# A change to a kernel

A Trainium2 kernel in Tile for eight cores. Each change is traced through the code before it is run; then its result is given, and at the end why.

## The inputs

From the reference program:

~~~python
kernel_name = 'mk_cond_resid_d2_seqx_r4_fb6a28'
~~~

The reference program's inputs, by name, type and shape, before any split over the cores:

~~~text
x: bfloat16 [4, 512, 256]
cond_1024: bfloat16 [4, 256]
L0_cond_w_q: bfloat16 [256, 256]
L0_cond_b_q: bfloat16 [256]
L0_cond_w_k: bfloat16 [256, 256]
L0_cond_b_k: bfloat16 [256]
L0_cond_w_v: bfloat16 [256, 256]
L0_cond_b_v: bfloat16 [256]
L0_cond_w_o: bfloat16 [256, 256]
L0_cond_b_o: bfloat16 [256]
L0_cond_w_f1: bfloat16 [256, 1024]
L0_cond_b_f1: bfloat16 [1024]
L0_cond_w_f2: bfloat16 [1024, 256]
L0_cond_b_f2: bfloat16 [256]
L0_cond_w_ada: bfloat16 [256, 1536]
L0_cond_b_ada: bfloat16 [1536]
L1_cond_Wx: bfloat16 [256, 1024]
L1_cond_Wh: bfloat16 [256, 1024]
L1_cond_b: bfloat16 [1024]
~~~

## The kernel

This version passes the check below.

~~~python
import math
import concourse.bass as bass
from concourse import mybir
AF = mybir.ActivationFunctionType
ALU = mybir.AluOpType
AX = mybir.AxisListType
F32 = mybir.dt.float32
BF = mybir.dt.bfloat16
N_ITER = 10
LAG = 3
NCH = 4
def _beta(a, b):
    return math.exp(math.lgamma(a) + math.lgamma(b) - math.lgamma(a + b))
RATIO = _beta(8.0, 0.5) / _beta(128.0, 0.5)
EPS = 1e-7
MAXT = 1.0 - 1e-05
CLIP = 0.5 * math.log((1.0 + MAXT) / (1.0 - MAXT))
def input_shard_spec():
    b = ("core_a", "core_b")
    return {"x": (b, None, None), "cond_1024": (b, None)}
def kernel(tc, ins, outs):
    nc = tc.nc
    V, A, P, G = nc.vector, nc.scalar, nc.tensor, nc.gpsimd
    out = outs[0]
    pid = nc.partition_id()
    par = nc.s_assert_within(pid % 2, 0, 1) if hasattr(nc, "s_assert_within") else pid % 2
    import contextlib
    es = contextlib.ExitStack()
    es2 = contextlib.ExitStack()
    sb = es.enter_context(tc.sbuf_pool(name="sb", bufs=1))
    def T(shape, dt, name):
        return sb.tile(shape, dt, name=name)
    nc.scalar.preload_act_table_set("natural_log_exp_and_others")
    xb = T([128, 4, 256], BF, "xb")
    x_own = ins["x"][0, bass.ds(par * 256, 256), :].rearrange("(j p) d -> p j d", p=128)
    x_oth = ins["x"][0, bass.ds((1 - par) * 256, 256), :].rearrange("(j p) d -> p j d", p=128)
    condT = T([128, 2], BF, "condT")
    w_ada = T([128, 2, 1536], BF, "w_ada")
    b_ada = T([1, 1536], BF, "b_ada")
    wqkv = T([128, 2, 768], BF, "wqkv")
    bqkv = T([1, 768], BF, "bqkv")
    wo = T([128, 2, 256], BF, "wo")
    bo = T([1, 256], BF, "bo")
    wf1 = T([128, 2, 1024], BF, "wf1")
    bf1 = T([1, 1024], BF, "bf1")
    wf2 = T([128, 8, 256], BF, "wf2")
    bf2 = T([1, 256], BF, "bf2")
    wx = T([128, 2, 1024], BF, "wx")
    bx = T([1, 1024], BF, "bx")
    wh = T([128, 2, 1024], BF, "wh")
    def kview(name):
        return ins[name].rearrange("(k p) n -> p k n", p=128)
    def row(name):
        return ins[name].rearrange("(o n) -> o n", o=1)
    nc.sync.dma_start(out=xb[:, 0:2, :], in_=x_own)
    nc.scalar.dma_start(out=xb[:, 2:4, :], in_=x_oth)
    with nc.allow_non_contiguous_dma(reason="small transposed vector"):
        nc.scalar.dma_start(out=condT[:], in_=ins["cond_1024"].rearrange("o (k p) -> p (o k)", p=128))
    nc.scalar.dma_start(out=b_ada[:], in_=row("L0_cond_b_ada"))
    nc.sync.dma_start(out=w_ada[:, :, 0:512], in_=kview("L0_cond_w_ada")[:, :, 0:512])
    for n, nm in enumerate(["q", "k", "v"]):
        nc.sync.dma_start(out=wqkv[:, :, n * 256:(n + 1) * 256], in_=kview("L0_cond_w_" + nm))
    for n, nm in enumerate(["q", "k", "v"]):
        nc.sync.dma_start(out=bqkv[:, n * 256:(n + 1) * 256], in_=row("L0_cond_b_" + nm))
    nc.sync.dma_start(out=w_ada[:, :, 512:1536], in_=kview("L0_cond_w_ada")[:, :, 512:1536])
    for dst, nm in ((bo, "L0_cond_b_o"), (bf2, "L0_cond_b_f2"), (bf1, "L0_cond_b_f1"), (bx, "L1_cond_b")):
        nc.sync.dma_start(out=dst[:], in_=row(nm))
    for dst, nm in ((wo, "L0_cond_w_o"), (wf1, "L0_cond_w_f1"), (wf2, "L0_cond_w_f2"), (wx, "L1_cond_Wx"), (wh, "L1_cond_Wh")):
        nc.sync.dma_start(out=dst[:], in_=kview(nm))
    ident = T([128, 128], BF, "ident")
    ones = T([128, 256], BF, "ones")
    tiny = T([128, 1], F32, "tiny")
    lfloor = T([128, 1], F32, "lfloor")
    V.memset(ones[:], 1.0)
    G.memset(tiny[:], EPS * EPS)
    G.memset(lfloor[:], 2.0 * math.log(EPS))
    G.memset(ident[:], 1.0)
    G.affine_select(out=ident[:], in_=ident[:], pattern=[[1, 128]], base=0, channel_multiplier=-1,
                    compare_op=ALU.is_equal, fill=0.0)
    pads = [T([128, 16, 32], BF, f"pad{i}") for i in range(6)]
    vaug = [T([128, 16, 17], BF, f"vaug{t}") for t in range(4)]
    for i in (0, 2, 1, 3, 4, 5):
        G.memset(pads[i][:], 0.0)
    for i in range(2, 6):
        G.memset(pads[i][:, :, 16:17], 1.0)
    for t in range(4):
        G.memset(vaug[t][:, :, 16:17], 1.0)
    cnt = [0]
    ET = mybir.EngineType
    def small(n, nm="s"):
        cnt[0] += 1
        return T([128, n], F32, f"{nm}{cnt[0]}")
    def act(o, i, f, **kw):
        return A.activation(o, i, f, **kw)
    def inv_norm(S, n, scale):
        r = small(n, "iv")
        act(r[:], S, AF.Ln, bias=tiny[:], scale=scale)
        act(r[:], r[:], AF.Exp, scale=-0.5)
        return r
    def clip_scale(S, n):
        r = inv_norm(S, n, 1.0 / (CLIP * CLIP))
        V.tensor_scalar(out=r[:], in0=r[:], scalar1=1.0, scalar2=None, op0=ALU.min)
        return r
    junk = T([128, 2048], BF, "junk")
    jk = [0]
    def sumsq(src, dst, w=256):
        o = 256 * (jk[0] % 8)
        jk[0] += 1
        act(junk[:, o:o + w], src, AF.Square, accum_out=dst)
    def log_layernorm_y(Sx, mean, var, n):
        L, nn, l1, l2 = small(n, "L"), small(n, "n"), small(n, "la"), small(n, "lb")
        act(L[:], Sx, AF.Ln, bias=tiny[:])
        yield
        act(nn[:], L[:], AF.Exp, scale=0.5)
        yield
        V.tensor_scalar(out=nn[:], in0=nn[:], scalar1=EPS, scalar2=MAXT, op0=ALU.max, op1=ALU.min)
        yield
        act(l1[:], nn[:], AF.Ln, bias=1.0)
        yield
        act(l2[:], nn[:], AF.Ln, bias=1.0, scale=-1.0)
        yield
        V.tensor_tensor(out=l1[:], in0=l1[:], in1=l2[:], op=ALU.subtract)
        yield
        V.reciprocal(l1[:], l1[:])
        yield
        w, rs = small(n, "w"), small(n, "rs")
        V.scalar_tensor_tensor(out=w[:], in0=l1[:], scalar=4e-6, in1=l1[:], op0=ALU.mult, op1=ALU.mult)
        yield
        V.scalar_tensor_tensor(out=w[:], in0=Sx, scalar=EPS * EPS, in1=w[:], op0=ALU.max, op1=ALU.mult)
        yield
        V.tensor_tensor(out=w[:], in0=w[:], in1=var, op=ALU.add)
        yield
        act(w[:], w[:], AF.Ln)
        yield
        act(rs[:], w[:], AF.Exp, scale=-0.5)
        yield
        return rs
    def run(gen):
        while True:
            try:
                next(gen)
            except StopIteration as e:
                return e.value
    def log_layernorm(*a):
        return run(log_layernorm_y(*a))
    x1f = [T([128, 256], F32, f"x1f{t}") for t in range(2)]
    x1T = [T([128, 2, 128], BF, f"x1T{t}") for t in range(2)]
    Sx = T([128, 4], F32, "Sx")
    adaB = [T([128, 2, 256], BF, f"ada{n}") for n in range(3)]
    condB = T([128, 2, 128], BF, "condB")
    boB, bf2B = T([128, 256], BF, "boB"), T([128, 256], BF, "bf2B")
    xg0 = [T([128, 256], F32, f"xg0{t}") for t in range(2)]
    with tc.psum_pool(name="pa", bufs=1) as pa:
        def ada(n):
            ps = pa.tile([128, 2, 256], F32, name="ada_ps", tag="qk", bufs=4)
            pf = ps[:].rearrange("p a b -> p (a b)")
            for k in range(2):
                P.matmul(pf, condB[:, k, :], w_ada[:, k, n * 512:(n + 1) * 512], start=(k == 0), stop=False)
            P.matmul(pf, ones[0:1, 0:128], b_ada[0:1, n * 512:(n + 1) * 512], start=False, stop=True)
            for j in range(2):
                A.add(adaB[n][:, j, :], ps[:, j, :], 1.0) if (n, j) in ((0, 1), (2, 0)) else A.copy(adaB[n][:, j, :], ps[:, j, :])
        mv = T([128, 4, 2], F32, "mv0")
        V.tensor_copy(condB[:], condT[:].unsqueeze(2).to_broadcast([128, 2, 128]))
        for t in range(4):
            sumsq(xb[:, t, :], Sx[:, t:t + 1])
        for t in range(4):
            st = small(6, "bn")
            V.bn_stats(out=st[:], in_=xb[:, t, :])
            V.bn_aggr(out=mv[:, t, :], in_=st[:])
        rs = log_layernorm(Sx[:], mv[:, :, 0], mv[:, :, 1], 4)
        ada(0)
        u = [T([128, 256], BF, f"u{t}") for t in range(4)]
        xm = [T([128, 256], BF, f"xm{t}") for t in range(4)]
        xmT = [T([128, 2, 128], BF, f"xmT{t}") for t in range(4)]
        kT = T([128, 4, 4, 128], BF, "kT")
        qT = T([128, 2, 4, 128], BF, "qT")
        Su = [small(2, "Su") for _ in range(2)]
        for t in range(4):
            V.scalar_tensor_tensor(out=u[t][:], in0=xb[:, t, :], scalar=mv[:, t, 0:1], in1=adaB[0][:, 1, :],
                                   op0=ALU.subtract, op1=ALU.mult)
        for t in range(4):
            V.scalar_tensor_tensor(out=u[t][:], in0=u[t][:], scalar=rs[:, t:t + 1], in1=adaB[0][:, 0, :],
                                   op0=ALU.mult, op1=ALU.add)
            sumsq(u[t][:], Su[t // 2][:, t % 2:t % 2 + 1])
            if t % 2:
                cs = clip_scale(Su[t // 2][:], 2)
                for j in (t - 1, t):
                    V.tensor_scalar(out=xm[j][:], in0=u[j][:], scalar1=cs[:, j % 2:j % 2 + 1], scalar2=None, op0=ALU.mult)
        qks = []
        for t in range(4):
            lo = 0 if t < 2 else 256
            qk = pa.tile([128, 512], F32, name="qk_ps", tag="qk", bufs=4)
            qks.append(qk)
            P.matmul(qk[:, lo:512], ones[0:1, 0:128], bqkv[0:1, lo:512], start=True, stop=False)
            pt = pa.tile([128, 2, 128], BF, name="xT_ps", tag="tp", bufs=2)
            for k in range(2):
                P.transpose(pt[:, k, :], xm[t][:, k * 128:(k + 1) * 128], ident[:])
            A.copy(xmT[t][:], pt[:])
            for k in range(2):
                P.matmul(qk[:, lo:512], xmT[t][:, k, :], wqkv[:, k, lo:512], start=False, stop=(k == 1))
        def head_factors(srcs, w, name):
            nh = w // 16
            N = nh * len(srcs)
            g = N // 16
            sh = small(N + g, "sh")
            for j, src in enumerate(srcs):
                sq = sb.tile([128, 512], F32, name="sq", tag="sq", bufs=3)
                act(sq[:, 0:w], src, AF.Square)
                V.tensor_reduce(out=sh[:, j * nh:(j + 1) * nh], in_=sq[:, 0:w].rearrange("p (h d) -> p h d", d=16), axis=AX.X, op=ALU.add)
            V.tensor_reduce(out=sh[:, N:N + g], in_=sh[:, 0:N].rearrange("p (g h) -> p g h", h=16), axis=AX.X, op=ALU.add)
            r = inv_norm(sh[:], N + g, 1.0 / (CLIP * CLIP))
            V.tensor_scalar(out=r[:, N:N + g], in0=r[:, N:N + g], scalar1=1.0, scalar2=RATIO, op0=ALU.min, op1=ALU.mult)
            fh = small(N, "fh")
            V.tensor_tensor(out=fh[:].rearrange("p (g h) -> p g h", h=16), in0=r[:, 0:N].rearrange("p (g h) -> p g h", h=16),
                            in1=r[:, N:N + g].unsqueeze(2).to_broadcast([128, g, 16]), op=ALU.min)
            return fh
        def scaled(dst, src, f):
            V.tensor_tensor(out=dst, in0=src.rearrange("p (h d) -> p h d", d=16), in1=f.unsqueeze(2).to_broadcast([128, 16, 16]), op=ALU.mult)
        def pad_T(pad, dst):
            pt = pa.tile([128, 4, 128], BF, name="qT_ps", tag="tp", bufs=2)
            for g in range(4):
                P.transpose(pt[:, g, :], pad[:, g * 4:(g + 1) * 4, :].rearrange("p h d -> p (h d)"), ident[:])
            A.copy(dst, pt[:])
        for t in range(2):
            f = head_factors([qks[t][:]], 512, "qk")
            scaled(pads[t][:, :, 0:16], qks[t][:, 0:256], f[:, 0:16])
            scaled(pads[2 + t][:, :, 0:16], qks[t][:, 256:512], f[:, 16:32])
            pad_T(pads[t], qT[:, t])
            pad_T(pads[2 + t], kT[:, :, t, :])
        f = head_factors([qks[2][:, 256:512], qks[3][:, 256:512]], 256, "k")
        for t in (2, 3):
            scaled(pads[2 + t][:, :, 0:16], qks[t][:, 256:512], f[:, (t - 2) * 16:(t - 1) * 16])
            pad_T(pads[2 + t], kT[:, :, t, :])
        for pr in range(2):
            vp = pa.tile([128, 2, 256], F32, name="v_ps", tag="v", bufs=2)
            for j in range(2):
                P.matmul(vp[:, j, :], ones[0:1, 0:128], bqkv[0:1, 512:768], start=True, stop=False)
                for k in range(2):
                    P.matmul(vp[:, j, :], xmT[2 * pr + j][:, k, :], wqkv[:, k, 512:768], start=False, stop=(k == 1))
            fv = head_factors([vp[:].rearrange("p a b -> p (a b)")], 512, "v")
            for j in range(2):
                scaled(vaug[2 * pr + j][:, :, 0:16], vp[:, j, :], fv[:, 16 * j:16 * j + 16])
        ada(1)
        ada(2)
        ps = pa.tile([128, 2, 256], F32, name="ada_ps", tag="qk", bufs=4)
        for j, (brow, dst) in enumerate(((bo, boB), (bf2, bf2B))):
            P.matmul(ps[:, j, :], ones[0:1, 0:128], brow[:], start=True, stop=True)
            A.copy(dst[:], ps[:, j, :])
        for t in range(2):
            G.tensor_tensor(out=xg0[t][:], in0=xb[:, t, :], in1=adaB[1][:, 0, :], op=ALU.mult)
    qTa = [[T([128, 128], BF, f"qTa{t}{g}") for g in range(4)] for t in range(2)]
    osb = [T([128, 16, 17], F32, f"osb{t}") for t in range(2)]
    def mobius(t, lin, pre, biasB, gB, xgv, xbase, S_base, dst, add=None):
        ol, go, xa = [T([128, 256], F32, f"{nm}{cnt[0]}_{t}") for nm in ("ol", "go", "xal")]
        jk2 = T([128, 256], F32, f"jk2_{cnt[0]}_{t}")
        S, xg, om, Sh = small(2, "S"), small(1, "xg"), small(1, "om"), small(1, "Sh")
        V.tensor_scalar(out=om[:], in0=S_base, scalar1=-1.0, scalar2=1.0, op0=ALU.mult, op1=ALU.add)
        yield
        V.scalar_tensor_tensor(out=ol[:], in0=lin, scalar=pre, in1=biasB, op0=ALU.mult, op1=ALU.add)
        yield
        sumsq(ol[:], S[:, 0:1])
        yield
        V.tensor_tensor(out=go[:], in0=ol[:], in1=gB, op=ALU.mult)
        yield
        sumsq(go[:], S[:, 1:2])
        yield
        V.scalar_tensor_tensor(out=jk2[:], in0=ol[:], scalar=1.0, in1=xgv, op0=ALU.mult, op1=ALU.mult, accum_out=xg[:])
        yield
        L, d, n2, W = small(2, "L"), small(1, "d"), small(1, "n2"), small(1, "W")
        act(L[:], S[:], AF.Ln, bias=tiny[:])
        yield
        V.tensor_scalar(out=d[:], in0=L[:, 0:1], scalar1=-2.0 * math.log(CLIP), scalar2=0.0, op0=ALU.add, op1=ALU.max)
        yield
        V.scalar_tensor_tensor(out=n2[:], in0=L[:, 1:2], scalar=d[:], in1=lfloor[:], op0=ALU.subtract, op1=ALU.max)
        yield
        V.tensor_tensor(out=d[:], in0=d[:], in1=n2[:], op=ALU.add)
        yield
        na, e, th, ty, rc = small(1, "na"), small(1, "e"), small(1, "th"), small(1, "ty"), small(1, "rc")
        act(na[:], n2[:], AF.Exp, scale=0.5)
        yield
        act(e[:], na[:], AF.Exp, scale=-2.0)
        yield
        act(W[:], d[:], AF.Exp, scale=-0.5)
        yield
        V.tensor_scalar(out=rc[:], in0=e[:], scalar1=1.0, scalar2=None, op0=ALU.add)
        yield
        V.tensor_scalar(out=th[:], in0=e[:], scalar1=-1.0, scalar2=1.0, op0=ALU.mult, op1=ALU.add)
        yield
        V.reciprocal(rc[:], rc[:])
        yield
        V.tensor_tensor(out=th[:], in0=th[:], in1=rc[:], op=ALU.mult)
        yield
        A1, y2h, den = small(1, "A1"), small(1, "y2h"), small(1, "den")
        V.tensor_tensor(out=ty[:], in0=th[:], in1=W[:], op=ALU.mult)
        yield
        V.scalar_tensor_tensor(out=y2h[:], in0=th[:], scalar=0.5, in1=th[:], op0=ALU.mult, op1=ALU.mult)
        yield
        V.tensor_scalar(out=A1[:], in0=xg[:], scalar1=ty[:], scalar2=0.5, op0=ALU.mult, op1=ALU.add)
        yield
        V.scalar_tensor_tensor(out=den[:], in0=y2h[:], scalar=S_base, in1=A1[:], op0=ALU.mult, op1=ALU.add)
        yield
        V.tensor_scalar(out=den[:], in0=den[:], scalar1=0.5 * EPS, scalar2=None, op0=ALU.max)
        yield
        V.reciprocal(den[:], den[:])
        yield
        al, be = small(1, "al"), small(1, "be")
        V.scalar_tensor_tensor(out=al[:], in0=A1[:], scalar=y2h[:], in1=den[:], op0=ALU.add, op1=ALU.mult)
        yield
        V.scalar_tensor_tensor(out=be[:], in0=ty[:], scalar=om[:], in1=den[:], op0=ALU.mult, op1=ALU.mult)
        yield
        V.tensor_scalar(out=be[:], in0=be[:], scalar1=0.5, scalar2=None, op0=ALU.mult)
        yield
        if add is None:
            act(xa[:], xbase, AF.Identity, scale=al[:])
            yield
        else:
            V.scalar_tensor_tensor(out=xa[:], in0=xbase, scalar=al[:], in1=add, op0=ALU.mult, op1=ALU.add)
            yield
        V.scalar_tensor_tensor(out=dst, in0=go[:], scalar=be[:], in1=xa[:], op0=ALU.mult, op1=ALU.add)
        yield
    def transposed(pool, src, dst, eng=None):
        pt = pool.tile([128, 2, 128], BF, name="t_ps", tag="tp", bufs=1)
        for k in range(2):
            P.transpose(pt[:, k, :], src[:, k * 128:(k + 1) * 128], ident[:])
        (eng or A.copy)(dst[:], pt[:])
    def clip_scale_y(S, n):
        r = inv_norm(S, n, 1.0 / (CLIP * CLIP))
        yield
        V.tensor_scalar(out=r[:], in0=r[:], scalar1=1.0, scalar2=None, op0=ALU.min)
        yield
        return r
    def post(t, pool, mtag, nb):
        def mt(shape, nm):
            return pool.tile(shape, F32, name=nm, tag=mtag, bufs=nb)
        o = osb[t]
        ro, ro2, red, F = small(16, "ro"), small(16, "ro2"), small(16, "red"), small(16, "F")
        sqo = T([128, 16, 16], F32, f"sqo{t}")
        V.reciprocal(ro[:], o[:, :, 16])
        yield
        act(sqo[:], o[:, :, 0:16], AF.Square)
        yield
        V.tensor_tensor(out=ro2[:], in0=ro[:], in1=ro[:], op=ALU.mult)
        yield
        V.tensor_reduce(out=red[:], in_=sqo[:], axis=AX.X, op=ALU.add)
        yield
        V.tensor_tensor(out=ro2[:], in0=red[:], in1=ro2[:], op=ALU.mult)
        yield
        r = inv_norm(ro2[:], 16, (RATIO / CLIP) ** 2)
        yield
        V.scalar_tensor_tensor(out=F[:], in0=r[:], scalar=1.0 / RATIO, in1=ro[:], op0=ALU.min, op1=ALU.mult)
        yield
        tb = T([128, 16, 16], BF, f"tb{t}")
        V.tensor_tensor(out=tb[:], in0=o[:, :, 0:16], in1=F[:].unsqueeze(2).to_broadcast([128, 16, 16]), op=ALU.mult)
        yield
        tT = T([128, 2, 128], BF, f"tT{t}")
        transposed(pool, tb[:].rearrange("p h d -> p (h d)"), tT)
        yield
        F2, St, jj = small(16, "F2"), small(1, "St"), small(16, "jj")
        V.tensor_tensor(out=F2[:], in0=F[:], in1=F[:], op=ALU.mult)
        yield
        V.scalar_tensor_tensor(out=jj[:], in0=F2[:], scalar=1.0, in1=red[:], op0=ALU.mult, op1=ALU.mult, accum_out=St[:])
        yield
        cst = yield from clip_scale_y(St[:], 1)
        ol = mt([128, 256], "ol_ps")
        for k in range(2):
            P.matmul(ol[:], tT[:, k, :], wo[:, k, :], start=(k == 0), stop=(k == 1))
        xa = T([128, 256], F32, f"xa{t}")
        yield from mobius(t, ol[:], cst[:], boB[:], adaB[1][:, 0, :], xg0[t][:], xb[:, t, :], Sx[:, t:t + 1], xa[:])
        st, mv2, y = small(6, "bn"), small(2, "mv"), T([128, 256], F32, f"y{t}")
        V.bn_stats(out=st[:], in_=xa[:])
        yield
        Sa = small(1, "Sa")
        sumsq(xa[:], Sa[:])
        yield
        V.bn_aggr(out=mv2[:], in_=st[:])
        yield
        V.scalar_tensor_tensor(out=y[:], in0=xa[:], scalar=mv2[:, 0:1], in1=adaB[2][:, 0, :], op0=ALU.subtract, op1=ALU.mult)
        yield
        xg1 = T([128, 256], F32, f"xg1{t}")
        G.tensor_tensor(out=xg1[:], in0=xa[:], in1=adaB[2][:, 1, :], op=ALU.mult)
        yield
        rs2 = yield from log_layernorm_y(Sa[:], mv2[:, 0:1], mv2[:, 1:2], 1)
        Su2, ub = small(1, "Su"), T([128, 256], BF, f"ub{t}")
        V.scalar_tensor_tensor(out=y[:], in0=y[:], scalar=rs2[:], in1=adaB[1][:, 1, :], op0=ALU.mult, op1=ALU.add)
        yield
        sumsq(y[:], Su2[:])
        yield
        cs2 = yield from clip_scale_y(Su2[:], 1)
        V.tensor_scalar(out=ub[:], in0=y[:], scalar1=cs2[:], scalar2=None, op0=ALU.mult)
        yield
        uT = T([128, 2, 128], BF, f"uT{t}")
        transposed(pool, ub, uT)
        yield
        f1T = [T([128, 4, 128], BF, f"f1T{t}{j}") for j in range(2)]
        sqf = [T([128, 4, 128], BF, f"sqf{t}{j}") for j in range(2)]
        for j in range(2):
            fp = mt([128, 4, 128], "f1_ps")
            for c in range(4):
                c0 = (4 * j + c) * 128
                for k in range(2):
                    P.matmul(fp[:, c, :], wf1[:, k, c0:c0 + 128], uT[:, k, :], start=(k == 0), stop=False)
                P.matmul(fp[:, c, :], bf1[0:1, c0:c0 + 128], ones[0:1, 0:128], start=False, stop=True)
            V.tensor_copy(f1T[j][:], fp[:])
            yield
            act(sqf[j][:], fp[:], AF.Square)
            yield
        nrm = pool.tile([128, 1], F32, name="nrm_ps", tag="tp", bufs=1)
        f2 = mt([128, 256], "f2_ps")
        for c in range(8):
            P.matmul(nrm[:], sqf[c // 4][:, c % 4, :], ones[:, 0:1], start=(c == 0), stop=(c == 7))
        for c in range(8):
            P.matmul(f2[:], f1T[c // 4][:, c % 4, :], wf2[:, c, :], start=(c == 0), stop=(c == 7))
        cf = yield from clip_scale_y(nrm[:], 1)
        yield from mobius(t, f2[:], cf[:], bf2B[:], adaB[2][:, 1, :], xg1[:], xa[:], Sa[:], x1f[t][:], add=xb[:, t, :])
        x1b = T([128, 256], BF, f"x1b{t}")
        V.tensor_copy(x1b[:], x1f[t][:])
        yield
        transposed(pool, x1b, x1T[t], V.tensor_copy)
        yield
    with tc.psum_pool(name="pb", bufs=1) as pb, tc.manual_schedule(engines={ET.PE, ET.Activation, ET.DVE}):
        ops = [None, None]
        sts, pTs = {}, {}
        NH = 32
        def hd(k):
            return k // 16, (k % 16) // 4, k % 4
        def score_max(k):
            t, g, h = hd(k)
            s = pb.tile([128, 512], F32, name="s_ps", tag="s", bufs=3)
            P.matmul(s[:], qT[32 * h:32 * h + 32, t, g, :], kT[32 * h:32 * h + 32, g, :, :].rearrange("p a b -> p (a b)"),
                     start=True, stop=True)
            V.tensor_reduce(out=pads[t][:, 4 * g + h, 16:17], in_=s[:], axis=AX.X, op=ALU.max, negate=True)
        def aug(t, g):
            pt = pb.tile([128, 128], BF, name="qTa_ps", tag="tp", bufs=1)
            P.transpose(pt[:], pads[t][:, g * 4:(g + 1) * 4, :].rearrange("p h d -> p (h d)"), ident[:])
            A.copy(qTa[t][g][:], pt[:])
        def probs(k):
            t, g, h = hd(k)
            st = pb.tile([128, 4, 128], F32, name="st_ps", tag="st", bufs=2)
            for kt in range(4):
                P.matmul(st[:, kt, :], kT[32 * h:32 * h + 32, g, kt, :], qTa[t][g][32 * h:32 * h + 32, :], start=True, stop=True)
            pTs[k] = sb.tile([128, 4, 128], BF, name="pT", tag="pT", bufs=4)
            act(pTs[k][:], st[:], AF.Exp, scale=0.25)
        def weighted(k):
            t, g, h = hd(k)
            if k % 16 == 0:
                ops[t] = pb.tile([128, 16, 17], F32, name="o_ps", tag="o", bufs=1)
            for kt in range(4):
                P.matmul(ops[t][:, k % 16, :], pTs[k][:, kt, :], vaug[kt][:, k % 16, :], start=(kt == 0), stop=(kt == 3))
            if k % 16 == 15:
                A.copy(osb[t][:], ops[t][:])
        posts = []
        for k in range(NH + 8):
            if k < NH:
                score_max(k)
            if k >= 4 and k % 4 == 0 and k <= NH:
                aug(*hd(k - 4)[:2])
            if 6 <= k < NH + 6:
                probs(k - 6)
            if k >= 8:
                weighted(k - 8)
            if k == 24:
                posts.append(post(0, pb, "m", 1))
            if posts:
                next(posts[0])
                if k >= NH:
                    next(posts[0])
        posts.append(post(1, pb, "s", 3))
        while posts:
            for p in list(posts):
                try:
                    next(p)
                except StopIteration:
                    posts.remove(p)
    n = 256 // NCH
    W = n + 1
    ev = T([128, 8, 512], BF, "ev")
    with tc.psum_pool(name="pd", bufs=1) as pd:
        gates = [0, 1, 3, 2]
        acc = [[pd.tile([128, 2, 2, n], F32, name=f"acc{c}{b}") for b in range(2)] for c in range(NCH)]
        HD = [T([128, 257, 2], BF, f"HD{p}") for p in range(2)]
        Hb = [[T([128, n, 2], BF, f"H{p}{c}") for c in range(NCH)] for p in range(2)]
        Hf = T([128, 256, 2], BF, "Hf")
        IF = [T([128, 2, 2, W], BF, f"IF{c}") for c in range(NCH)]
        D1 = [T([128, 2, W], BF, f"D1{c}") for c in range(NCH)]
        C = [T([128, 2, W], F32, f"C{c}") for c in range(NCH)]
        GG = [T([128, 2, n], BF, f"GG{c}") for c in range(NCH)]
        OO = [T([128, n, 2], BF, f"OO{c}") for c in range(NCH)]
        TC = [T([128, n, 2], BF, f"TC{c}") for c in range(NCH)]
        for c in range(NCH):
            G.memset(IF[c][:], 0.0)
            G.memset(D1[c][:], 0.0)
        EV = [T([128, 9, 4], F32, f"EV{k}") for k in range(N_ITER - LAG + 1)]
        SD = [T([128, 4], F32, f"SD{k}") for k in range(N_ITER)]
        G.memset(EV[0][:], 0.0)
        for k in range(N_ITER - LAG + 1):
            if k:
                G.memset(EV[k][:, 8, 2:4], 0.0)
            G.tensor_copy(EV[k][:, 8, 0:2], condT[:])
        gpid = nc.gpsimd.partition_id()
        gpar = gpid % 2
        idx = nc.s_assert_within(nc.gpsimd.snap(8 + gpar * (gpid - 9)), 0, 8)
        def bnd(k, lo):
            return EV[k][:, bass.ds(idx, 1), lo:lo + 2].rearrange("p o c -> p (o c)")
        def hview(c, p, last):
            return Hf[:, c * n:(c + 1) * n, :] if last else Hb[p][c][:]
        def gate_mms(c, w, rhs, ncol, start):
            for b in range(2):
                first = start
                for gi in range(2):
                    for hf in range(2):
                        c0 = gates[2 * b + gi] * 256 + hf * 128
                        for k in range(2):
                            P.matmul(acc[c][b][:, gi, hf, 0:ncol], w[:, k, c0:c0 + 128], rhs(k), start=first, stop=False,
                                     skip_group_check=True)
                            first = False
                        if start:
                            P.matmul(acc[c][b][:, gi, hf, :], bx[0:1, c0:c0 + 128], ones[0:1, 0:n], start=False, stop=False,
                                     skip_group_check=True)
        NX = N_ITER - LAG
        cc = es2.enter_context(tc.collective(replica_groups=[list(range(8))], shared_outs=[EV[k + 1][:, 0:8, :] for k in range(NX)] + [ev[:]],
                                             sems=NX + 1))
        with tc.manual_schedule(engines={ET.Pool, ET.PE, ET.Activation, ET.DVE}):
            G.tensor_copy(HD[0][:, 0, :], bnd(0, 0))
            G.tensor_copy(D1[0][:, :, 0], bnd(0, 2))
            incs = {}
            NS = N_ITER * NCH
            cur = 0
            for s in range(N_ITER * NCH + 2):
                it, c = divmod(s, NCH)
                live = it < N_ITER
                pit, pcn = divmod(s - 1, NCH)
                if live:
                    if it == 0:
                        gate_mms(c, wx, lambda k: x1T[c * n // 128][:, k, (c * n) % 128:(c * n) % 128 + n], n, True)
                        if c == 0:
                            gate_mms(c, wh, lambda k: HD[0][:, 0:1, k], 1, False)
                    else:
                        gate_mms(c, wh, lambda k: HD[it % 2][:, c * n:(c + 1) * n, k], n, False)
                    if c:
                        G.tensor_copy(D1[c][:, :, 0], C[c - 1][:, :, W - 1])
                    act(IF[c][:, :, :, 1:W], acc[c][0][:], AF.Sigmoid)
                    act(GG[c][:], acc[c][1][:, 0], AF.Tanh)
                if 1 <= s <= NS:
                    act(TC[pcn][:].rearrange("p n h -> p h n"), C[pcn][:, :, 1:W], AF.Tanh)
                if live:
                    act(OO[c][:].rearrange("p n h -> p h n"), acc[c][1][:, 1], AF.Sigmoid)
                    V.tensor_tensor(out=D1[c][:, :, 1:W], in0=IF[c][:, 0, :, 1:W], in1=GG[c][:], op=ALU.mult)
                if s >= 2:
                    qit, qc = divmod(s - 2, NCH)
                    if qit < N_ITER - 1:
                        hd = HD[(qit + 1) % 2][:, qc * n + 1:(qc + 1) * n + 1, :]
                        hv = hview(qc, qit % 2, False)
                        if qit == 0:
                            V.tensor_copy(hd, hv)
                        else:
                            V.tensor_tensor(out=hd, in0=hv, in1=hview(qc, 1 - qit % 2, False), op=ALU.subtract)
                if live:
                    V.tensor_tensor_scan(C[c][:].rearrange("p a b -> p (a b)"), IF[c][:, 1].rearrange("p a b -> p (a b)"),
                                         D1[c][:].rearrange("p a b -> p (a b)"), initial=0.0, op0=ALU.mult, op1=ALU.add)
                if 1 <= s <= NS:
                    V.tensor_tensor(out=hview(pcn, pit % 2, pit == N_ITER - 1), in0=OO[pcn][:], in1=TC[pcn][:], op=ALU.mult)
                if live and c == 1 and 1 <= it <= NX:
                    j = it - 1
                    G.tensor_copy(SD[j][:, 0:2], Hb[j % 2][NCH - 1][:, n - 1, :])
                    G.tensor_copy(SD[j][:, 2:4], C[NCH - 1][:, :, W - 1])
                    incs[j] = cc.remote_dma_broadcast_einops(EV[it][:, 0:8, :], SD[j][:], remote_sem=cc.sems[j], repeat="R p f -> S p R f")
                if live and c == 2 and it + 1 < N_ITER:
                    src = max(it + 2 - LAG, 0)
                    hb = HD[(it + 1) % 2][:, 0, :]
                    if src != cur:
                        cc.wait_inc(cc.sems[src - 1], incs[src - 1], acquire=[EV[src][:, 0:8, :]])
                        G.tensor_tensor(out=hb, in0=bnd(src, 0), in1=bnd(cur, 0), op=ALU.subtract)
                        G.tensor_copy(D1[0][:, :, 0], bnd(src, 2))
                        cur = src
                    else:
                        G.memset(hb, 0.0)
    with tc.psum_pool(name="pe", bufs=1) as pd:
        ob = T([128, 2, 256], BF, "ob")
        for c in range(2):
            pt = pd.tile([128, 2, 128], BF, name="h_ps", tag="h", bufs=2)
            for hf in range(2):
                P.transpose(pt[:, hf, :], Hf[:, c * 128:(c + 1) * 128, hf], ident[:])
            V.tensor_tensor(out=ob[:, c, :], in0=pt[:].rearrange("p a b -> p (a b)"), in1=x1f[c][:], op=ALU.add)
        inc = cc.remote_dma_broadcast_einops(ev[:], ob[:].rearrange("p a b -> p (a b)"), remote_sem=cc.sems[NX], repeat="R p f -> S p R f")
        cc.wait_inc(cc.sems[NX], inc, acquire=[ev[:]])
        es2.close()
        nc.sync.dma_start(out=out.rearrange("b (h j p) d -> p (b h) j d", h=2, p=128),
                          in_=ev[:].rearrange("p r (j d) -> p r j d", j=2))
    es.close()
~~~

## The check

Each version is built for the chip and then run in the instruction-level simulator with its race detector on. The run must end, and the outputs must be finite and agree with the reference within bounds. A version can fail by a data race, a semaphore race, a deadlock, NaN or inf, wrong values, a read of memory that it has not written, or a refusal by the build. The simulator fills memory that was never written with NaN and refuses most reads of bytes that still belong to an earlier tile. Tile gives a tile its slot at its first write; tiles of one tag take their slots in the order in which the code first writes them, while other ready work may be reordered; a deadlock over slots is found when the kernel is built.

## Change 1, to the kernel above

~~~diff
--- before.py
+++ after.py
@@ -42,11 +42,11 @@
     wo = T([128, 2, 256], BF, "wo")
     bo = T([1, 256], BF, "bo")
     wf1 = T([128, 2, 1024], BF, "wf1")
-    bf1 = T([1, 1024], BF, "bf1")
+    bf1 = [T([4, 128], BF, f"bf1{j}") for j in range(2)]
     wf2 = T([128, 8, 256], BF, "wf2")
     bf2 = T([1, 256], BF, "bf2")
     wx = T([128, 2, 1024], BF, "wx")
-    bx = T([1, 1024], BF, "bx")
+    bx = [T([4, 128], BF, f"bx{j}") for j in range(2)]
     wh = T([128, 2, 1024], BF, "wh")
     def kview(name):
         return ins[name].rearrange("(k p) n -> p k n", p=128)
@@ -63,8 +63,11 @@
     for n, nm in enumerate(["q", "k", "v"]):
         nc.sync.dma_start(out=bqkv[:, n * 256:(n + 1) * 256], in_=row("L0_cond_b_" + nm))
     nc.sync.dma_start(out=w_ada[:, :, 512:1536], in_=kview("L0_cond_w_ada")[:, :, 512:1536])
-    for dst, nm in ((bo, "L0_cond_b_o"), (bf2, "L0_cond_b_f2"), (bf1, "L0_cond_b_f1"), (bx, "L1_cond_b")):
+    for dst, nm in ((bo, "L0_cond_b_o"), (bf2, "L0_cond_b_f2")):
         nc.sync.dma_start(out=dst[:], in_=row(nm))
+    for dst, nm in ((bf1, "L0_cond_b_f1"), (bx, "L1_cond_b")):
+        for j in range(2):
+            nc.sync.dma_start(out=dst[j][:], in_=ins[nm].rearrange("(b r p) -> b r p", b=2, p=128)[j])
     for dst, nm in ((wo, "L0_cond_w_o"), (wf1, "L0_cond_w_f1"), (wf2, "L0_cond_w_f2"), (wx, "L1_cond_Wx"), (wh, "L1_cond_Wh")):
         nc.sync.dma_start(out=dst[:], in_=kview(nm))
     ident = T([128, 128], BF, "ident")
@@ -77,6 +80,12 @@
     G.memset(ident[:], 1.0)
     G.affine_select(out=ident[:], in_=ident[:], pattern=[[1, 128]], base=0, channel_multiplier=-1,
                     compare_op=ALU.is_equal, fill=0.0)
+    block = {}
+    for w in (128, 64):
+        bl = block[w] = T([4, 4 * w], BF, f"block{w}")
+        G.memset(bl[:], 1.0)
+        G.affine_select(out=bl[:], in_=bl[:], pattern=[[1, 4 * w]], base=0, channel_multiplier=-w, compare_op=ALU.is_ge, fill=0.0)
+        G.affine_select(out=bl[:], in_=bl[:], pattern=[[-1, 4 * w]], base=w - 1, channel_multiplier=w, compare_op=ALU.is_ge, fill=0.0)
     pads = [T([128, 16, 32], BF, f"pad{i}") for i in range(6)]
     vaug = [T([128, 16, 17], BF, f"vaug{t}") for t in range(4)]
     for i in (0, 2, 1, 3, 4, 5):
@@ -389,17 +398,21 @@
         V.tensor_scalar(out=ub[:], in0=y[:], scalar1=cs2[:], scalar2=None, op0=ALU.mult)
         yield
         uT = T([128, 2, 128], BF, f"uT{t}")
+        def f1_bias(j):
+            fp = mt([128, 4, 128], "f1_ps")
+            P.matmul(fp[:].rearrange("p a b -> p (a b)"), bf1[j][:], block[128][:], start=True, stop=False, skip_group_check=True)
+            return fp
+        fps = [f1_bias(j) for j in range(min(nb, 2))]
         transposed(pool, ub, uT)
         yield
         f1T = [T([128, 4, 128], BF, f"f1T{t}{j}") for j in range(2)]
         sqf = [T([128, 4, 128], BF, f"sqf{t}{j}") for j in range(2)]
         for j in range(2):
-            fp = mt([128, 4, 128], "f1_ps")
+            fp = fps[j] if j < len(fps) else f1_bias(j)
             for c in range(4):
                 c0 = (4 * j + c) * 128
                 for k in range(2):
-                    P.matmul(fp[:, c, :], wf1[:, k, c0:c0 + 128], uT[:, k, :], start=(k == 0), stop=False)
-                P.matmul(fp[:, c, :], bf1[0:1, c0:c0 + 128], ones[0:1, 0:128], start=False, stop=True)
+                    P.matmul(fp[:, c, :], wf1[:, k, c0:c0 + 128], uT[:, k, :], start=False, stop=(k == 1), skip_group_check=True)
             V.tensor_copy(f1T[j][:], fp[:])
             yield
             act(sqf[j][:], fp[:], AF.Square)
@@ -417,7 +430,8 @@
         yield
         transposed(pool, x1b, x1T[t], V.tensor_copy)
         yield
-    with tc.psum_pool(name="pb", bufs=1) as pb, tc.manual_schedule(engines={ET.PE, ET.Activation, ET.DVE}):
+    pb = es.enter_context(tc.psum_pool(name="pb", bufs=1))
+    with tc.manual_schedule(engines={ET.PE, ET.Activation, ET.DVE}):
         ops = [None, None]
         sts, pTs = {}, {}
         NH = 32
@@ -443,11 +457,11 @@
         def weighted(k):
             t, g, h = hd(k)
             if k % 16 == 0:
-                ops[t] = pb.tile([128, 16, 17], F32, name="o_ps", tag="o", bufs=1)
+                ops[t] = pb.tile([128, 512], F32, name="o_ps", tag="o", bufs=1)[:, 0:272].rearrange("p (h d) -> p h d", d=17)
             for kt in range(4):
                 P.matmul(ops[t][:, k % 16, :], pTs[k][:, kt, :], vaug[kt][:, k % 16, :], start=(kt == 0), stop=(kt == 3))
             if k % 16 == 15:
-                A.copy(osb[t][:], ops[t][:])
+                A.copy(osb[t][:], ops[t])
         posts = []
         for k in range(NH + 8):
             if k < NH:
@@ -464,19 +478,37 @@
                 next(posts[0])
                 if k >= NH:
                     next(posts[0])
-        posts.append(post(1, pb, "s", 3))
+        posts.append(post(1, pb, "st", 2))
+        n = 256 // NCH
+        accb = [pb.tile([128, 512], F32, name=f"acc{c}", tag="s" if c < 3 else "o", bufs=3 if c < 3 else 1) for c in range(NCH)]
+        acc = [[accb[c][:, 256 * b:256 * b + 256].rearrange("p (g h n) -> p g h n", g=2, h=2) for b in range(2)] for c in range(NCH)]
+        for c in range(NCH):
+            for b in range(2):
+                P.matmul(acc[c][b].rearrange("p g h n -> p (g h n)"), bx[b][:], block[64][:], start=(b == 0), stop=False,
+                         skip_group_check=True)
+        def gate_mms(c, w, rhs, ncol):
+            for b in range(2):
+                for gi in range(2):
+                    for hf in range(2):
+                        c0 = (2 * b + gi) * 256 + hf * 128
+                        for k in range(2):
+                            P.matmul(acc[c][b][:, gi, hf, 0:ncol], w[:, k, c0:c0 + 128], rhs(k), start=False, stop=False,
+                                     skip_group_check=True)
+        def xw(t):
+            for c in range(t * NCH // 2, (t + 1) * NCH // 2):
+                gate_mms(c, wx, lambda k: x1T[t][:, k, (c * n) % 128:(c * n) % 128 + n], n)
+        done = 0
         while posts:
             for p in list(posts):
                 try:
                     next(p)
                 except StopIteration:
                     posts.remove(p)
-    n = 256 // NCH
+                    xw(done)
+                    done += 1
     W = n + 1
     ev = T([128, 8, 512], BF, "ev")
-    with tc.psum_pool(name="pd", bufs=1) as pd:
-        gates = [0, 1, 3, 2]
-        acc = [[pd.tile([128, 2, 2, n], F32, name=f"acc{c}{b}") for b in range(2)] for c in range(NCH)]
+    if True:
         HD = [T([128, 257, 2], BF, f"HD{p}") for p in range(2)]
         Hb = [[T([128, n, 2], BF, f"H{p}{c}") for c in range(NCH)] for p in range(2)]
         Hf = T([128, 256, 2], BF, "Hf")
@@ -503,19 +535,6 @@
             return EV[k][:, bass.ds(idx, 1), lo:lo + 2].rearrange("p o c -> p (o c)")
         def hview(c, p, last):
             return Hf[:, c * n:(c + 1) * n, :] if last else Hb[p][c][:]
-        def gate_mms(c, w, rhs, ncol, start):
-            for b in range(2):
-                first = start
-                for gi in range(2):
-                    for hf in range(2):
-                        c0 = gates[2 * b + gi] * 256 + hf * 128
-                        for k in range(2):
-                            P.matmul(acc[c][b][:, gi, hf, 0:ncol], w[:, k, c0:c0 + 128], rhs(k), start=first, stop=False,
-                                     skip_group_check=True)
-                            first = False
-                        if start:
-                            P.matmul(acc[c][b][:, gi, hf, :], bx[0:1, c0:c0 + 128], ones[0:1, 0:n], start=False, stop=False,
-                                     skip_group_check=True)
         NX = N_ITER - LAG
         cc = es2.enter_context(tc.collective(replica_groups=[list(range(8))], shared_outs=[EV[k + 1][:, 0:8, :] for k in range(NX)] + [ev[:]],
                                              sems=NX + 1))
@@ -531,19 +550,18 @@
                 pit, pcn = divmod(s - 1, NCH)
                 if live:
                     if it == 0:
-                        gate_mms(c, wx, lambda k: x1T[c * n // 128][:, k, (c * n) % 128:(c * n) % 128 + n], n, True)
                         if c == 0:
-                            gate_mms(c, wh, lambda k: HD[0][:, 0:1, k], 1, False)
+                            gate_mms(c, wh, lambda k: HD[0][:, 0:1, k], 1)
                     else:
-                        gate_mms(c, wh, lambda k: HD[it % 2][:, c * n:(c + 1) * n, k], n, False)
+                        gate_mms(c, wh, lambda k: HD[it % 2][:, c * n:(c + 1) * n, k], n)
                     if c:
                         G.tensor_copy(D1[c][:, :, 0], C[c - 1][:, :, W - 1])
-                    act(IF[c][:, :, :, 1:W], acc[c][0][:], AF.Sigmoid)
-                    act(GG[c][:], acc[c][1][:, 0], AF.Tanh)
+                    act(IF[c][:, :, :, 1:W], acc[c][0], AF.Sigmoid)
+                    act(GG[c][:], acc[c][1][:, 1], AF.Tanh)
                 if 1 <= s <= NS:
                     act(TC[pcn][:].rearrange("p n h -> p h n"), C[pcn][:, :, 1:W], AF.Tanh)
                 if live:
-                    act(OO[c][:].rearrange("p n h -> p h n"), acc[c][1][:, 1], AF.Sigmoid)
+                    act(OO[c][:].rearrange("p n h -> p h n"), acc[c][1][:, 0], AF.Sigmoid)
                     V.tensor_tensor(out=D1[c][:, :, 1:W], in0=IF[c][:, 0, :, 1:W], in1=GG[c][:], op=ALU.mult)
                 if s >= 2:
                     qit, qc = divmod(s - 2, NCH)
@@ -574,10 +592,10 @@
                         cur = src
                     else:
                         G.memset(hb, 0.0)
-    with tc.psum_pool(name="pe", bufs=1) as pd:
+    if True:
         ob = T([128, 2, 256], BF, "ob")
         for c in range(2):
-            pt = pd.tile([128, 2, 128], BF, name="h_ps", tag="h", bufs=2)
+            pt = pb.tile([128, 2, 128], BF, name="h_ps", tag="tp", bufs=1)
             for hf in range(2):
                 P.transpose(pt[:, hf, :], Hf[:, c * 128:(c + 1) * 128, hf], ident[:])
             V.tensor_tensor(out=ob[:, c, :], in0=pt[:].rearrange("p a b -> p (a b)"), in1=x1f[c][:], op=ALU.add)
~~~

### Trace

1. Inventory, in the diff's order.
   - `bf1` and `bx` change from one [1, 1024] row to two [4, 128] tiles each, loaded by four small DMAs.
   - New Pool-built masks are `block[128]` [4, 512] and `block[64]` [4, 256].
   - `post` writes the f1 bias first through `f1_bias`, up front for `min(nb, 2)` tiles. The weight matmuls then use `start=False`.
   - Pool `pb` moves onto `es` and stays open to the end.
   - The `o` tile becomes [128, 512], used through a 272-column view.
   - `post(1)` takes tag `st` (2 slots) instead of `s` (3).
   - The gate accumulators move to `pb` as `accb[0..2]` on `s` and `accb[3]` on `o`, one bank per chunk. The bias comes first, and `xw` runs when a post ends.
   - The `gates` permutation is gone, so GG and OO swap indices.
   - The final `h_ps` uses tag `tp`.

2. Bias load. `"(b r p) -> b r p", b=2, p=128` over 1024 elements gives r=4, and `[j]` is [4, 128], matching the tile. Row r of half j holds bias j*512 + r*128 + p. The DMA stays on sync with the dtype it had, so no cast is added. Every row of each tile is written.

3. Masks. `memset` 1, then keep where n - w*p >= 0, then keep where w - 1 - n + w*p >= 0. For w=128, partition 0 keeps 0..127, partition 2 keeps 256..383, and partition 3 keeps 384..511. For w=64, partition 3 keeps 192..255. These are Pool ops on SBUF tiles, kept in order by Tile's waits, before any reader. This closes.

4. f1 bias. `P.matmul(fp..., bf1[j][:], block[128][:], start=True ...)` has K=4, M=128, N=512, which is one full bank. out[p, 128c+t] = bf1[j][c, p] = bias[(4j+c)*128 + p], and the weight matmul for `c0 = (4 * j + c) * 128` lands in the same `fp[:, c, :]`. The `start=True` clears the bank's bits and then sets all 512 columns. The Trainium skill (PSUM) states that a matmul without the first flag adds where the bit is set. Could another start clear those bits in between? The transpose between writes a `tp` bank, and no later matmul into `fp` has a start. Both k passes therefore add.

5. Slots in post 0 (`m`, 1 slot). Writers in order are ol, f1_0, f1_1, f2. `f1_bias(0)` comes after mobius, whose only read of `lin` is its second DVE op, emitted earlier. With nb=1, `fps` has one entry. `f1_bias(1)` is therefore called in trip j=1, after `tensor_copy(f1T[0])` and `act(sqf[0])`. f2 follows the reads of f1_1. No writer precedes its release.

6. Slots in post 1 (`st`, 2 slots). The last `st` tile of `probs(31)` is read by Exp at k=37, before post 1 begins. ol takes one slot and f1_0 the other. f1_1 needs ol's slot, and ol's DVE read is already emitted. f2 needs a slot freed by f1_0, and both its readers are emitted earlier. Nothing on PE waits for an instruction placed behind it.

7. Does the single `tp` slot tangle between the two posts? `transposed` emits its transposes and its copy in one generator step. The nrm matmuls and the Ln that reads nrm (inside `inv_norm`, before the first yield of `clip_scale_y`) also fall in one step. The slot cannot be held across an interleave.

8. Banks in `pb`: s 3, tp 1, st 2, o 1, m 1, which makes 8 × 2 KiB. `pa` is closed before `pb` opens, and the later pools `pd` and `pe` are gone. SBUF sheds 4096 bytes of rows and gains 1024 + 1024 + 512, so no sum is needed.

9. Accumulator allocation. `accb[0..2]` need the `s` slots of heads 29..31, whose DVE max reductions are emitted at k<=31. `accb[3]` needs the `o` slot, and `ops[1]` is read by `A.copy(osb[1][:], ops[t])` at k=39, before the bias matmuls. `post(1)` is a lazy generator and has emitted nothing yet. The `o` view is 16 × 17 = 272 columns, so the shape is unchanged.

10. Bits in `accb[c]`. b=0 has `start=True`, clearing the bank and writing columns 0..255. b=1 has `start=False` into 256..511: bits clear, so it overwrites rather than adding to NaN or old scores. PE keeps that order under the manual schedule, and TensorE matmuls complete in program order by the Trainium skill. No other tile takes `s` or `o` afterwards, so later matmuls always add.

11. Gate mapping. Column block (b, g, h) gets bias row r = 2g+h of half b, which is index (2b+g)*256 + h*128 and equals the new `c0`. Formerly b=1 held gates 3 and 2; GG read index 0 (gate 3) and OO index 1 (gate 2). Now b=1 holds 2 and 3; GG reads index 1 (gate 3) and OO index 0 (gate 2). IF still reads gates 0 and 1. The values agree.

12. `xw`. Both posts have the same number of yields, and post 0 has taken 24 steps before the `while`, so it ends first. `xw(0)` uses `x1T[0]` for chunks 0 and 1 at token offsets 0 and 64. `xw(1)` does chunks 2 and 3 from `x1T[1]`. Each x1T copy is the last instruction of its post, emitted before. In the scan loop, it=0 adds only the single-column boundary for c=0.

13. Can PE and ACT meet in a shared bank? The sigmoid reads columns 0..255 of `accb[c]` while b=1 matmuls of the same trip write 256..511 of that bank; formerly these were separate banks. Columns are disjoint, so address overlap alone would not order them, and the skill's PSUM page says such a pair collides. Tile, however, serializes any same-bank pair of two engines within a tensor, and `accb[c]` is one tensor, so IF waits for the b=1 matmuls. In the other direction, trip it+1's matmuls read HD columns made from `Hb[c]`, hence from OO's result, so ACT's reads are done first.

14. Row tiles. The skill warns about two TensorE writes into one bank from different row tiles. The K=4 bias starts at partition 0 and the K=128 matmuls cover row group 0 as well, so they share rows rather than run side by side. Score matmuls at partition 96 in an `s` bank are separated from the acc bias by the DVE read that frees the slot.

15. Names and tail. `n` is set before `xw`, and `acc` entries are now views with every `[:]` dropped at their uses. `h_ps` on one `tp` slot has its DVE read between the two trips. `es2.close()` precedes `es.close()`. The collective's lines and semaphores are untouched.

16. Weighing. No fault survived. The riskiest new access is ACT reading half of `accb[c]` while PE writes the other half, closed by Tile's same-bank ordering within a tensor. Next is the b=1 bias without start, closed by b=0's clear of the bank. The forecast is a pass.

Verdict before the run: it passes the check (chance of passing: 86 in 100).

### Result

The version passed the check.

## Why change 1 passed

A near version deadlocked:

~~~text
concourse.bass_interp.DeadlockException: Deadlock detected!
Tile acc1_1011 (needed by I-1019, InstMatmult from kernel.py::487) is waiting for a slot of tag 's' of pool 'pb' (bufs=3); all of that tag's slots are held by acc0_1008, acc0_1009, acc1_1010.
If the tiles on a line above must be live at the same time, raise bufs= for their tag or give some of them another tag.
Core 0, ins I-1020, InstMatmult from kernel.py::487 deadlocked waiting for instruction I-1019, InstMatmult from kernel.py::487 to start in instruction I-1020
Core 0, ins I-1021, InstMatmult from kernel.py::487 deadlocked waiting for instruction I-1020, InstMatmult from kernel.py::487 to start in instruction I-1021
[cut]
~~~

From that version to this one:

~~~diff
--- before.py
+++ after.py
@@ -481,6 +481,6 @@
         posts.append(post(1, pb, "st", 2))
         n = 256 // NCH
-        acc = [[pb.tile([128, 512], F32, name=f"acc{c}", tag="s" if c < 3 else "o", bufs=3 if c < 3 else 1)[:, 256 * b:256 * b + 256]
-                .rearrange("p (g h n) -> p g h n", g=2, h=2) for b in range(2)] for c in range(NCH)]
+        accb = [pb.tile([128, 512], F32, name=f"acc{c}", tag="s" if c < 3 else "o", bufs=3 if c < 3 else 1) for c in range(NCH)]
+        acc = [[accb[c][:, 256 * b:256 * b + 256].rearrange("p (g h n) -> p g h n", g=2, h=2) for b in range(2)] for c in range(NCH)]
         for c in range(NCH):
             for b in range(2):
~~~

The change could most easily have broken at the accumulators' slots. `accb = [pb.tile([128, 512], ...) for c in range(NCH)]` calls `tile()` once per chunk. That gives three tiles on tag `s` (3 slots) and one on `o` (1 slot). `acc` then only cuts each tile into two 256-column views, one per `b`. Each slot is free by then: the last head's scores are reduced at k=31, and `A.copy(osb[t][:], ops[t])` reads the last `o` tile at k=39.

In the near version `pb.tile(...)` stood inside `for b in range(2)`, so it made two tiles per chunk, six for `s` and two for `o`. The message names the holders `acc0_1008`, `acc0_1009` and `acc1_1010`, and `acc1_1011` waiting. The holders are still needed by the scan loop, whose instructions come later. I-1019 waits for a slot, and I-1020 waits behind I-1019 on PE. A slot goes to a tile, not to a view; that rule comes from the message and the code.

The single tile also keeps the bias start correct. `start=(b == 0)` clears one shared bank, and the b=1 bias then finds its bits clear and overwrites, as the Trainium skill's PSUM page states.

On a chip. No chip run of this version is shown, and a pass in the simulator leaves that open.

The trace in hindsight. The forecast was right. Steps 8 and 9 decided it: eight banks, one accumulator tile per slot, each old reader emitted earlier. Step 9 assigns `accb[0..2]` to `s` and `accb[3]` to `o`, but does not dwell on one `tile()` call per chunk, which is the line that separates this version from the near one. Step 16 ranks the bank shared by PE and ACT as riskiest; the near run points to the slots instead. Recounted: post 0 takes 16 + 8 = 24 steps before the `while`; SBUF sheds 4096 bytes and gains 2560. The pass bears out, for the simulator, the bias clearing of step 10. The bank ordering of step 13 rests on Tile's same-bank rule.

To carry over. When tiles move onto a tag with few slots, count the `tile()` calls that are live together, including those inside nested comprehensions, and not the views cut from them.
